# A change to a kernel

A Trainium2 kernel in raw Bass. Each change is traced through the code before it is run; then its result is given, and at the end why.

## The inputs

The reference program's inputs, by name, type and shape:

~~~text
x: float32 [32, 64, 256]
ctx_2048: float32 [32, 64, 256]
mask_BxS2_bk0: bool [32, 64]
g_xattn: float32 [2]
g_ffn: float32 [2]
L0_xattn_Wh: float32 [2, 128, 128]
L0_xattn_wg_w: float32 [256, 256]
L0_xattn_wo_w: float32 [256, 256]
L0_xattn_gn_gamma: float32 [256]
L0_xattn_gn_beta: float32 [256]
L0_ffn_gate_w: float32 [32, 256]
L0_ffn_bias_corr: float32 [32]
L0_ffn_up_w: float32 [32, 128, 256]
L0_ffn_down_w: float32 [32, 256, 128]
L0_ffn_shared_up_w: float32 [512, 256]
L0_ffn_shared_down_w: float32 [256, 512]
L1_ffn_w_gate: float32 [1024, 256]
L1_ffn_w_up: float32 [1024, 256]
L1_ffn_w_down: float32 [256, 1024]
L1_ffn_ln_weight: float32 [1024]
~~~

## The kernel

This version passes the check below. Parts that the changes do not touch are left out, as marked.

~~~python
from contextlib import ExitStack
import concourse.bass as bass
import numpy as np
from concourse import mybir
F32 = mybir.dt.float32
F16 = mybir.dt.float16
BF16 = mybir.dt.bfloat16
U32 = mybir.dt.uint32
I32 = mybir.dt.int32
U8 = mybir.dt.uint8
ALU = mybir.AluOpType
ACT = mybir.ActivationFunctionType
AX = mybir.AxisListType
P = 128
B, S, D = 32, 64, 256
T = B * S
NT = T // P
NP = NT // 2
K = D // P
H, HD = 2, 128
E, G, TOPG, TOPK, CAP = 32, 8, 4, 4, 128
# ... lines 22 to 24 left out
I = 1024
NI = I // P
NG = E // 2
ROUTE_SCALE = 2.5
GN_EPS, LN_EPS, RMS_EPS, Q_EPS = 1e-3, 1e-5, 1e-6, 1e-5
# ... lines 30 to 32 left out
NEG = -1.6e31
SM_SCALE = 1.0 / 16.0
RA, RA_MASK = 25, 22
RA_STARTS = (0, 1, 2, 6, 7, 9, 11, 12, 13, 14, 15, 17, 19, 20, 21, 23, 24)
RB = 16
# ... lines 38 to 41 left out
    def at(self, per=1, plus=0):
        if self.j is None:
            return self.c * per + plus
        assert self.c * per + plus >= 0
        return self.j * (2 * per) + (self.c * per + plus)
# ... lines 47 to 53 left out
        for lag, stage in stages:
# ... lines 55 to 73 left out
def build(nc, a, out):
    with ExitStack() as ctx:
        def sb(name, shape, dt=F32):
            return ctx.enter_context(nc.sbuf_tensor(name, shape, dt))
        def sem(name):
            return ctx.enter_context(nc.semaphore(name))
        psum = ctx.enter_context(nc.psum_tensor("psum", [P, 8, 512], F32))
        xn_dram = nc.dram_tensor("xn_dram", (T, D), F32, kind="Internal").ap()
        ye_dram = nc.dram_tensor("ye_dram", (E * CAP, D), F32, kind="Internal").ap()
        ident = sb("ident", [P, P])
# ... lines 84 to 94 left out
        mscale = sb("mscale", [2, 2])
        mneg1 = sb("mneg1", [2, 1])
# ... lines 97 to 99 left out
        wg = sb("wg", [P, K, D])
        wo = sb("wo", [P, K, D])
# ... lines 102 to 105 left out
        shdn = sb("shdn", [P, NHS, D])
        upT = sb("upT", [P, E, K, P])
        dnT = sb("dnT", [P, E, D])
# ... lines 109 to 118 left out
        x_all = sb("x_all", [P, NT, D])
        ctx_all = sb("ctx_all", [P, NT, D])
        ctxT_all = sb("ctxT_all", [P, K, T])
        big = sb("big", [P, 2, NT * D])
# ... lines 123 to 128 stand in the diff
        ve = sb("ve", [P, 2, 2])
        rs = sb("rs", [P, 2, 2])
        sh = sb("sh", [P, 2, 2])
        bnx = sb("bnx", [P, 2, 2, 6])
        mvx = sb("mvx", [P, 2, 2, 2])
        vex = sb("vex", [P, 2, 2])
        rsx = sb("rsx", [P, 2, 2])
        shx = sb("shx", [P, 2, 2])
        xn = sb("xn", [P, 2, 2, D])
        xnT = sb("xnT", [P, 2, K, 2 * P])
        zr = sb("zr", [P, 2, 2, D])
# ... lines 140 to 157 left out
        eif2 = sb("eif", [P, 2, 2, TOPK])
        oh = wh[:, :, :].rearrange("p h (k e) -> p h k e", k=TOPK)
        mm = sb("mm", [P, 2, E], BF16)
        mcum = sb("mcum", [P, E], BF16)
        wsel = whT[:, :, :].rearrange("p h (k e) -> p h k e", k=TOPK)
        w4 = sb("w4", [P, 2, TOPK])
        wden = sb("wden", [P, 2, 1])
        wrec = sb("wrec", [P, 2, 1])
        wn = sb("wn", [P, 2, TOPK])
        posk = sb("posk", [P, 2, TOPK])
        vald = sb("vald", [P, 2, TOPK])
        dst = sb("dst", [P, 2, TOPK])
# ... lines 170 to 173 left out
        wk_all = sb("wk_all", [P, NT, TOPK])
        dst_all = sb("dst_all", [P, NT, TOPK], I32)
        xe = big[:, 0, 0:8 * D].rearrange("p (s e d) -> p s e d", s=4, e=2)
        xeT = xnT
# ... lines 178 to 184 stand in the diff
        prec = sb("prec", [P, 2, 2])
        prt = sb("prt", [P, 2, 2])
        pT = rh[:, 1, 0:4 * P].rearrange("p (s m) -> p s m", s=2)
        x3n = zr
# ... lines 189 to 223 left out
        wns, wqs = sem("route_weight_steps"), sem("ternary_steps")
# ... lines 225 to 234 left out
        am, at, bd = sem("a_matrix"), sem("a_transposed"), sem("a_blocks")
# ... lines 236 to 244 left out
        ra, pos2, rb, ix2, ia2 = sem("route_a"), sem("positions"), sem("route_b"), sem("slots_ready"), sem("slots_added")
        xg = [sem(f"tokens_gathered{i}") for i in range(8)]
        t3 = [sem(f"xe_transposed{e}") for e in range(2)]
        xeT3, u3, hr3 = sem("xeT_copied"), sem("h_ready"), sem("h_relu")
        h23, yd3, yc3 = sem("h_squared"), sem("ye_ready"), sem("ye_copied")
# ... lines 250 to 255 stand in the diff
        xn5, rs5, qa5, q5, t5, qT5 = sem("x3_normed"), sem("x3_rstd"), sem("x3_absmax"), sem("x3_quant"), sem("xq_transposed"), sem("xqT_copied")
        ga, gu = [sem(f"gate_ready{t}") for t in range(2)], [sem(f"up_ready{t}") for t in range(2)]
        sl, hd = [sem(f"silu_done{t}") for t in range(2)], [sem(f"h_done{t}") for t in range(2)]
        ssd, hwd = [sem(f"h_sumsq{t}") for t in range(2)], [sem(f"hw_done{t}") for t in range(2)]
        hqd, dwn = [sem(f"h_quant{t}") for t in range(2)], [sem(f"down_ready{t}") for t in range(2)]
        ht, hc = sem("hq_transposed"), sem("hqT_copied")
        fo = [sem(f"x4_ready{t}") for t in range(2)]
# ... lines 263 to 267 left out
        def hold(eng, *waits):
            waits = [(s, v) for s, v in waits if not isinstance(v, int) or v > 0]
            if eng.engine in wait_values and any(not isinstance(v, int) for _, v in waits):
                regs = iter(wait_values[eng.engine])
                values = []
                for _, v in waits:
                    if not isinstance(v, int):
                        reg = next(regs)
                        eng.reg_mov(reg, v)
                        v = reg
                    values.append(v)
                eng.wait_ge(half_ok, 1)
                waits = [(s, v) for (s, _), v in zip(waits, values)]
            for s, v in waits:
                eng.wait_ge(s, v)
        def tiles(i, n=2):
            return bass.ds(i.at(2), n)
        def tok(i):
            return bass.ds(i.at(2 * P), 2 * P)
        def xt(i, t):
            return x_all[:, bass.ds(i.at(2, t), 1), :].rearrange("p a d -> p (a d)")
# ... lines 289 to 292 left out
        def bank(b, *shape):
            v = psum[:, b, :]
            if len(shape) == 2:
                return v.rearrange("p (a b) -> p a b", a=shape[0])
            return v
        block = ctx.enter_context(nc.Block())
        @block.sync
        def _(sp):
# ... lines 301 to 305 left out
            sp.dma_start(ident[:, :], a["c_ident"]).then_inc(c_in, 16)
# ... lines 307 to 316 left out
            sp.dma_start(biasc[:, :], a["bias"].to_broadcast([P, E])).then_inc(c_w2, 16)
# ... lines 318 to 339 left out
            run_steps(sp, NG, [(0, store_ye)])
# ... lines 341 to 343 left out
            sp.wait_ge(yc3, NG)
            sp.dma_start(lnw, a["lnw"].to_broadcast([P, I])).then_inc(c_lnw, 16)
            ov = out.rearrange("(n p) d -> p n d", p=P)
            def store_out(i, s):
                hold(sp, (fo[0], i.c + 1), (fo[1], i.c + 1))
# ... lines 349 to 353 left out
        def _(pl):
            pl.memset(mhalf[:, :], -0.5).then_inc(half_ok, 1)
            pl.dma_start(gates[:, :], a["gates"].to_broadcast([P, 4])).then_inc(gates_in, 16)
            pl.dma_start(msk[:, :, :], a["mask"]).then_inc(mask_in, 16)
            pl.memset(ones[:, :], 1.0)
# ... lines 359 to 366 stand in the diff
            pl.memset(idxf[:, :], 0.0)
            pl.memset(bda[:, :, :], 0.0)
            pl.memset(sel[:, :], 1.0).then_inc(half_ok, 1)
# ... lines 370 to 375 left out
            pl.affine_select(out=mscale[:, :], in_=mscale[:, :], compare_op=ALU.is_equal, fill=0.0, base=0,
                             pattern=[[-1, 2]], channel_multiplier=1).then_inc(half_ok, 1)
            def rstd_shift(stats, val, mvb, veb, rsb, sh, eps, done):
                def stage(i, s):
                    hold(pl, (stats, val(i)))
                    pl.tensor_scalar(veb[:, s, :], mvb[:, s, :, 1], eps, None, ALU.add).then_inc(done, 1)
                    pl.tensor_scalar(sh[:, s, :], mvb[:, s, :, 0], -1.0, None, ALU.mult).then_inc(done, 1)
                    hold(pl, (done, i.at(4, 1)))
                    pl.tensor_tensor(rsb[:, s, :], veb[:, s, :], mhalf[:, 0:2], ALU.pow).then_inc(done, 1)
                    hold(pl, (done, i.at(4, 3)))
                    pl.tensor_tensor(sh[:, s, :], sh[:, s, :], rsb[:, s, :], ALU.mult).then_inc(done, 1)
                return stage
            def rstd(stats, val, mvb, veb, rsb, eps, done):
                def stage(i, s):
                    hold(pl, (stats, val(i)))
                    pl.tensor_scalar(veb[:, s, :], mvb[:, s, :, 1], eps, None, ALU.add).then_inc(done, 1)
                    hold(pl, (done, i.at(2, 1)))
                    pl.tensor_tensor(rsb[:, s, :], veb[:, s, :], mhalf[:, 0:2], ALU.pow).then_inc(done, 1)
                return stage
            for n in range(NP):
                rstd(st1, lambda i: i.at(4, 4), mv, ve, rs, LN_EPS, rs1)(Item(n), n % 2)
            def route_weights(i, s):
                hold(pl, (ra, i.at(RA, RA)), (rb, RB * i.c))
                pl.tensor_scalar(wden[:, :, :], wden[:, :, :], 1e-20, None, ALU.add).then_inc(wns, 1)
# ... lines 400 to 402 left out
                pl.tensor_tensor(wn[:, :, :], w4[:, :, :], wrec[:, :, :].to_broadcast([P, 2, TOPK]), ALU.mult)\
                  .then_inc(wns, 1)
                hold(pl, (wns, i.at(4, 3)))
                pl.tensor_scalar(wn[:, :, :], wn[:, :, :], tg[:, 2:3], ROUTE_SCALE, ALU.mult, ALU.mult).then_inc(wns, 1)
            pl.wait_ge(tg_ok, 1)
            run_steps(pl, NP, [
                (4, route_weights), (2, rstd_shift(x2, lambda i: i.at(5, 5), mvx, vex, rsx, shx, LN_EPS, rs2)),
                (0, rstd_shift(sto, lambda i: i.at(4, 4), mv, ve, rs, sh, GN_EPS, rso))])
            for s in range(2):
                pl.wait_ge(xnst[s], 16 * NP // 2)
            def gather_tokens(e):
                def stage(i, s):
                    q = i.c % 4
                    hold(pl, (ia2, NP), (t3[e], i.c - 3))
                    pl.indirect_dma_start(out=xe[:, q, e, :], out_offset=None, in_=xn_dram[:, :],
                                          in_offset=bass.IndirectOffsetOnAxis(ap=tix[:, 2 * i.c + e:2 * i.c + e + 1],
                                                                              axis=0),
                                          bounds_check=T - 1, oob_is_err=False).then_inc(xg[2 * q + e], 16)
                return stage
            run_steps(pl, NG, [(1, gather_tokens(1)), (0, gather_tokens(0))])
            pl.wait_ge(wqs, 3 * NG)
            for s in range(2):
# ... lines 425 to 431 stand in the diff
                            in_offset=bass.IndirectOffsetOnAxis(ap=dst_all[:, 2 * i.c + t, k:k + 1], axis=0),
# ... lines 433 to 440 stand in the diff
                pl.tensor_scalar(msq[:, s, :], sst[:, s, :], 1.0 / I, RMS_EPS, ALU.mult, ALU.add).then_inc(hss, 1)
                hold(pl, (hss, 2 * n + 1))
# ... lines 443 to 451 stand in the diff
                return act.activation(dst_ap, src, func, **kw).then_inc(done, 1)
            ctv = a["ctxT"].rearrange("(k p) t -> p k t", p=P)
            for n in range(NP):
# ... lines 455 to 461 left out
            def p1_v(i, s):
                hold(act, (v1, i.at(1, 1)))
                copy_to(v_all[:, tiles(i), :], bank(1, 2, D), vc1)
            def p1_t(i, s):
                hold(act, (t1, i.at(1, 1)))
                copy_to(xhT_all[:, :, tok(i)], bank(2, K, 2 * P), xhT1)
            def normalise(rsem, src, s, rsb, sh, done, dest, i, *waits):
                hold(act, (rsem, i.at(4, 4)), *waits)
                for t in range(2):
                    act.activation(dest[:, s, t, :], src(t), ACT.Identity, scale=rsb[:, s, t:t + 1],
                                   bias=sh[:, s, t:t + 1]).then_inc(done, 1)
            def z(i, s):
                normalise(rso, lambda t: bank(0, 2, D)[:, t, :], s, rs, sh, z2, zr, i, *slot_free(zt2, i))
            def xn_(i, s):
                normalise(rs2, lambda t: xt(i, t), s, rsx, shx, xn2, xn, i, *slot_free(t2, i),
                          *landed_before(xnst[s], i, s))
            def affine(i, s):
                hold(act, (zt2, i.at(1, 1)), (y2, i.c - 1), (c_w2, 16 * 11))
                for k in range(K):
                    ins = act.activation(tr[:, s, k, :], bank(2, K, 2 * P)[:, k, :], ACT.Identity,
                                         scale=gnp[:, 0, k:k + 1], bias=gnp[:, 1, k:k + 1])
                ins.then_inc(aff, 1)
            def copy_xnT(i, s):
                hold(act, (t2, i.at(1, 1)))
                copy_to(xnT8[:, i.c, :, :], bank(2, K, 2 * P), xnT2)
            def tanh_logits(i, s):
                hold(act, (lg2, i.at(1, 1)), (ra, RA * (i.c - 1) + 1))
                copy_to(lgt[:, :], bank(1)[:, 0:2 * E], lt2, ACT.Tanh, scale=0.5)
            def relu_shared(h):
                def stage(i, s):
                    hold(act, (su2[h], i.c + 1), (sd2, i.c - 1 if i.c < NSH else 0))
                    dest = rh if i.c < NSH else rh_late
                    copy_to(dest[:, s, h * 512:(h + 1) * 512], bank(6 + h), rl2[h], ACT.Relu)
                return stage
            def square_shared(i, s):
                hold(act, (rl2[0], i.c + 1), (rl2[1], i.c + 1))
                dest = rh if i.c < NSH else rh_late
                copy_to(dest[:, s, :], dest[:, s, :], sq2, ACT.Square)
            def token_rows(i, s):
                hold(act, (ra, i.at(RA, RA_MASK)), (ix2, i.c))
                for tt in range(2):
                    act.activation(te[:, tt, :], oh[:, tt, :, :].rearrange("p k e -> p (k e)"), ACT.Copy,
                                   scale=tokid[:, 2 * i.c + tt:2 * i.c + tt + 1]).then_inc(tes, 1)
# ... lines 505 to 514 left out
            def copy_xeT(i, s):
                hold(act, (t3[0], i.at(1, 1)), (t3[1], i.at(1, 1)), *slot_free(u3, i))
                copy_to(xeT[:, s, :, :], bank(2, K, 2 * P), xeT3)
            def square_h(i, s):
                hold(act, (u3, i.at(1, 1)), (h23, i.c - 1))
                copy_to(hr[:, s, 0, :], bank(3)[:, 0:2 * P], hr3, ACT.Relu)
                hold(act, (hr3, i.at(1, 1)), *slot_free(yd3, i))
                copy_to(h2T[:, s, 0, :], hr[:, s, 0, :], h23, ACT.Square)
            act.wait_ge(ia2, NP)
            run_steps(act, NG, [(0, copy_xeT), (1, square_h)])
# ... lines 525 to 531 left out
            for b in range(2):
                act.activation(mnegb[:, :, b, :], msk8[:, :, :], ACT.Identity, scale=mscale[:, b:b + 1],
                               bias=mneg1[:, :]).then_inc(mk, 1)
            def x2n(i, s):
# ... lines 536 to 546 stand in the diff
                hold(act, (pt4, i.c + 1), (ro4, i.c - 1))
                copy_to(pT[:, s, :], bank(4)[:, 0:2 * P], pc4, ACT.Identity, scale=tg[:, 1:2])
            def x3_norm(i, s):
                normalise(rs5, lambda t: xt(i, t), s, rsx, shx, xn5, x3n, i, (q5, 2 * (i.c - 1)))
            def copy_xqT(i, s):
                hold(act, (t5, i.c + 1), (gu[1], i.c - 1), (ga[1], i.c - 1))
                copy_to(xqT[:, s, :, :], bank(4, K, 2 * P), qT5, ACT.Identity, bias=q_down[:, :])
            def silu(t):
                def stage(i, s):
                    hold(act, (ga[t], i.c + 1), (hd[t], i.c), (sd2, NP))
                    act.activation(sg[:, t, :].rearrange("p (b n) -> p b n", b=2), psum[:, 0:2, :], ACT.Silu,
                                   scale=cgu[:, s, 0, t:t + 1]).then_inc(sl[t], 1)
                return stage
            def sumsq(t):
                def stage(i, s):
                    hold(act, (hd[t], i.c + 1), (ssd[1 - t], i.c + (0 if t == 0 else 1)), (hss, 2 * (i.c - 1)))
                    act.activation(sqj, hh[:, s, t, :], ACT.Square, accum_out=sst[:, s, t:t + 1]).then_inc(ssd[t], 1)
                return stage
            def hquant(t):
                def stage(i, s):
                    hold(act, (hsd, 5 * (i.c + 1)), (hwd[t], 2 * (i.c + 1)), (ht, 4 * i.c - 2 + 2 * t))
                    copy_to(hq[:, t, :], hw[:, s, t, :], hqd[t], ACT.Identity, scale=hs1[:, s, 3, t:t + 1],
                            bias=q_up[:, :])
                return stage
            def copy_hqT(c):
                t, b = divmod(c, 2)
                def stage(i, s):
                    hold(act, (ht, 4 * i.c + c + 1), (dwn[t], i.c))
                    copy_to(hqT[:, t, b * 512:(b + 1) * 512], bank(7), hc, ACT.Identity, bias=q_down[:, :])
                return stage
            def load_table(func, n):
                def stage(i, s):
                    hold(act, (tbl, 2 * i.c + n))
# ... lines 580 to 589 stand in the diff
                return pe.matmul(o, l, r, start=first, stop=last, skip_group_check=True)
            pe.wait_ge(half_ok, 5)
            pe.wait_ge(c_in, 16 * 2)
            for h in range(H):
                ins = mm_(bank(0)[:, h * HD:(h + 1) * HD], whT[:, h, :], whT[:, h, :])
            ins.then_inc(gram_ps, 1)
            for h in range(H):
                mm_(bank(3)[0:S, h * S:(h + 1) * S], bda[:, h, 0:S], bda[:, h, 0:S], h == 0, False)
            def p1_v(i, s):
                hold(pe, (c_ct[i.c], 16), (c_in2, 32), (vc1, i.c), (lt2, 1 if i.c == NP - 1 else 0))
                for t in range(2):
                    for h in range(H):
                        ins = mm_(bank(1, 2, D)[:, t, h * HD:(h + 1) * HD],
                                  ctxT_all[:, h, bass.ds((2 * i.c + t) * P, P)], wh[:, h, :])
                ins.then_inc(v1, 1)
            def p1_t(i, s):
                hold(pe, (xh1, i.at(2, 2)), *free(xhT1, i))
                for t in range(2):
                    for k in range(K):
                        ins = pe.transpose(bank(2, K, 2 * P)[:, k, t * P:(t + 1) * P],
                                           xn[:, s, t, k * P:(k + 1) * P], ident[:, :])
                ins.then_inc(t1, 1)
            def p1_p(i, s):
                hold(pe, (xhT1, i.at(1, 1)), *free(ptc1, i))
                for h in range(H):
                    ins = mm_(bank(0, H, 2 * P)[:, h, :], gram[:, h, :], xhT_all[:, h, tok(i)])
                ins.then_inc(pt1, 1)
            def p1_s(i, s):
                hold(pe, (ptc1, i.at(1, 1)), (c_ct[i.c], 16))
                for b in range(4):
                    for h in range(H):
                        ins = mm_(bank(3)[0:S, h * S:(h + 1) * S], ptr[:, s, h, b * S:(b + 1) * S],
                                  ctxT_all[:, h, bass.ds((4 * i.c + b) * S, S)], False, False)
                ins.then_inc(s1, 1)
            def p1_at(i, s):
                if i.c == 0:
                    hold(pe, (am, 4))
                    for h in range(H):
                        ins = pe.transpose(bank(4)[:, h * S:(h + 1) * S], amat[:, h, :], ident[0:S, 0:S])
# ... lines 629 to 671 left out
                def stage(i, s):
                    hold(pe, (xnT2, i.at(1, 1)), (rl2[h], i.c))
                    for n in range(2 * h, 2 * h + 2):
                        for k in range(K):
                            ins = mm_(psum[:, 6 + n // 2, (n % 2) * 256:(n % 2) * 256 + 256],
                                      shup[:, k, n * P:(n + 1) * P], xnT8[:, i.c, k, :], k == 0, k == K - 1)
                    ins.then_inc(su2[h], 1)
                return stage
            def p2_sd(t):
                def stage(i, s):
                    src = rh if i.c < NSH else rh_late
                    hold(pe, (sq2, i.c + 1), (sa2, i.c if i.c < NSH else NSH))
                    for n in range(NHS):
                        ins = mm_(bank(5 if i.c < NSH else i.c - 4, 2, D)[:, t, :],
                                  src[:, s, n * 256 + t * P:n * 256 + (t + 1) * P],
                                  shdn[:, n, :], n == 0, n == NHS - 1)
                    if t == 0:
                        ins.then_inc(sd2, 1)
                return stage
            def p2_pos(i, s):
# ... lines 692 to 697 left out
                mm_(pos[:, E:2 * E], ones[:, :], mcum[:, :], False, True).then_inc(pos2, 1)
# ... lines 699 to 708 left out
            def p3_t(e):
                def stage(i, s):
                    q = i.c % 4
                    hold(pe, (xg[2 * q + e], 16 * (i.c // 4 + 1)), *free(xeT3, i))
                    for k in range(K):
                        ins = pe.transpose(bank(2, K, 2 * P)[:, k, e * P:(e + 1) * P],
                                           xe[:, q, e, k * P:(k + 1) * P], ident[:, :])
                    ins.then_inc(t3[e], 1)
                return stage
            def p3_u(i, s):
                hold(pe, (xeT3, i.at(1, 1)), *free(hr3, i))
                for e in range(2):
                    for k in range(K):
                        w = upT[:, bass.ds(i.at(2, e), 1), k, :]
                        ins = mm_(bank(3)[:, e * P:(e + 1) * P], w.rearrange("p a h -> p (a h)"),
                                  xeT[:, s, k, e * P:(e + 1) * P], k == 0, k == K - 1)
                ins.then_inc(u3, 1)
            def p3_d(i, s):
                hold(pe, (h23, i.at(1, 1)), *slot_free(yc3, i))
                for e in range(2):
                    w = dnT[:, bass.ds(i.at(2, e), 1), :]
                    ins = mm_(bank(s, 2, D)[:, e, :], h2T[:, s, 0, e * P:(e + 1) * P],
# ... lines 731 to 733 left out
            mm_(bank(6)[:, 0:3], onesf[:, :], wabs[:, 0:3]).then_inc(wq_s, 1)
            pe.wait_ge(c_w3, 32)
            run_steps(pe, NG, [(0, p3_t(0)), (0, p3_t(1)), (1, p3_u), (2, p3_d)])
            pe.wait_ge(xeT3, NG)
            pe.wait_ge(hr3, NG)
            for n in range(NSH, NP):
                for h in range(2):
                    p2_su(h)(Item(n), n % 2)
# ... lines 742 to 747 stand in the diff
                    for k in range(K):
                        ins = pe.transpose(bank(4, K, 2 * P)[:, k, t * P:(t + 1) * P],
                                           xn[:, s, t, k * P:(k + 1) * P], ident[:, :])
                ins.then_inc(t4, 1)
            def score(i, s):
                hold(pe, (xT4, i.c + 1), (ex4, i.c))
                for t in range(2):
                    o = bank(5)[:, t * P:(t + 1) * P]
                    mm_(o, sel[:, :], mnegb[:, bass.ds(2 * i.c + t, 1), :, :].rearrange("p n a m -> p (n a m)"),
                        True, False)
                    for k in range(K):
                        ins = mm_(o, xnT[:, s, k, t * P:(t + 1) * P],
# ... lines 760 to 766 stand in the diff
            def read(i, s):
                hold(pe, (pc4, i.c + 1), (x34, 8 * i.c - 4), (rl2[0], NP), (c_ctx2, 16 if i.c >= NSH else 0))
                for t in range(2):
                    ins = mm_(bank(6, 2, D)[:, t, :], pT[:, s, t * P:(t + 1) * P],
# ... lines 771 to 777 stand in the diff
                                  xq16[:, s, t, k * P:(k + 1) * P, 0], ident16[:, :])
                ins.then_inc(t5, 1)
            def project(w, t, *before):
                def stage(i, s):
                    hold(pe, (qT5, i.c + 1), (sa2, NP if w else 0), *[(b[0], min(i.c + b[1], NP)) for b in before])
                    for b in range(2):
                        for k in range(K):
                            ins = mm_(psum[:, 2 * w + b, :], xqT[:, s, k, t * P:(t + 1) * P],
                                      q_w[:, w, k * I + b * 512:k * I + (b + 1) * 512], k == 0, k == K - 1)
                    ins.then_inc((gu if w else ga)[t], 1)
                return stage
            def hqt(c):
                t, b = divmod(c, 2)
                def stage(i, s):
                    hold(pe, (hqd[t], i.c + 1), (hc, 4 * i.c + c), (rl2[1], NP))
                    for n in range(4):
                        ins = mm_(bank(7)[:, n * P:(n + 1) * P],
                                  hq16[:, t, (4 * b + n) * P:(4 * b + n + 1) * P, 0], ident16[:, :])
                    ins.then_inc(ht, 1)
                return stage
            def down(t, *before):
                def stage(i, s):
                    hold(pe, (hc, 4 * i.c + 2 * t + 2), (fo[t], i.c), *[(b[0], min(i.c + b[1], NP)) for b in before])
                    for c in range(NI):
                        ins = mm_(bank(t)[:, 0:D], hqT[:, t, c * P:(c + 1) * P],
                                  q_w[:, 2, c * D:(c + 1) * D], c == 0, c == NI - 1)
                    ins.then_inc(dwn[t], 1)
                return stage
            pe.wait_ge(c_ctx, 16)
            pe.wait_ge(mk, 2)
# ... lines 808 to 817 stand in the diff
                def __init__(self, s_, i, per, n=0):
                    self.s, self.i, self.per, self.n = s_, i, per, n
                def __call__(self, ins):
                    self.n += 1
                    return ins.then_inc(self.s, 1)
                def sync(self, but=0):
                    hold(dve, (self.s, self.i.at(self.per, self.n - but)))
                def end(self):
                    assert self.n == self.per, (self.n, self.per)
            def stats(c, src, s, bnb, mvb):
                for t in range(2):
                    c(dve.bn_stats(bnb[:, s, t, :], src(t)))
                for t in range(2):
                    c.sync(1 - t)
                    c(dve.bn_aggr(mvb[:, s, t, :], bnb[:, s, t, :]))
            dve.wait_ge(half_ok, 1)
            def p1_stats(i, s):
                hold(dve, (c_x[i.c], 16))
                c = Chain(st1, i, 4)
                stats(c, lambda t: xt(i, t), s, bn, mv)
                c.end()
            def normalise(rsem, src, s, i, mvb, rsb, done, dest, *waits):
                hold(dve, (rsem, i.at(2, 2)), *waits)
                for t in range(2):
                    dve.tensor_scalar(dest[:, s, t, :], src(t), mvb[:, s, t, 0:1], rsb[:, s, t:t + 1],
                                      ALU.subtract, ALU.mult).then_inc(done, 1)
            def xtile(i):
                return lambda t: xt(i, t)
            def p1_norm(i, s):
                normalise(rs1, xtile(i), s, i, mv, rs, xh1, xn, (st1, i.at(4, 4)), *slot_free(t1, i))
# ... lines 848 to 850 left out
            def a_matrix(i, s):
# ... lines 852 to 854 left out
                dve.tensor_tensor(amat[:, :, 0:S], bank(3)[0:S, 0:H * S].rearrange("p (h t) -> p h t", h=H),
                                  dn[:, :, :], ALU.mult).then_inc(am, 1)
                dve.wait_ge(am, 1)
                dve.scalar_tensor_tensor(amat[:, :, S:2 * S], amat[:, :, 0:S], -1.0, amat[:, :, 0:S],
                                         ALU.mult, ALU.max).then_inc(am, 1)
# ... lines 860 to 876 left out
            def wy(i, s):
                hold(dve, (aff, i.at(1, 1)), (w2, i.at(1, 1)), *slot_free(y2, i))
                dve.scalar_tensor_tensor(wyT[:, s, :, :], bank(3, K, 2 * P), 0.0, tr[:, s, :, :],
                                         ALU.max, ALU.mult).then_inc(wy2, 1)
            def x1(part):
                def stage(i, s):
                    c = Chain(x2, i, 5, (0, 1, 3)[part])
                    if part == 0:
                        hold(dve, (y2, i.at(1, 1)))
                        c(dve.scalar_tensor_tensor(x_all[:, tiles(i), :], bank(4, 2, D), tg[:, 0:1],
                                                   x_all[:, tiles(i), :], ALU.mult, ALU.add))
                        return
                    for tt in range(2):
                        if part == 1:
                            if tt == 0:
                                c.sync()
                            c(dve.bn_stats(bnx[:, s, tt, :], xt(i, tt)))
                        else:
                            if tt == 0:
                                c.sync()
                            c(dve.bn_aggr(mvx[:, s, tt, :], bnx[:, s, tt, :]))
                return stage
            def shared(i, s):
                hold(dve, (sd2, i.at(1, 1)))
                dve.scalar_tensor_tensor(x_all[:, tiles(i), :], bank(5 if i.c < NSH else i.c - 4, 2, D), tg[:, 2:3],
                                         x_all[:, tiles(i), :], ALU.mult, ALU.add).then_inc(sa2, 1)
# ... lines 903 to 963 left out
            def route_b(part):
                def stage(i, s):
# ... lines 966 to 986 left out
                    if part >= 3:
                        for r in range(4 * part - 12, 4 * part - 8):
                            c(dve.tensor_scalar(ck[:, r, :], iota_c[:, :], posk[:, r // TOPK, r % TOPK:r % TOPK + 1],
                                                None, ALU.is_equal))
                    assert c.n == (*RB_STARTS, RB)[part + 1]
                return stage
            def add_slots(i, s):
                hold(dve, (ix2, i.at(1, 1)), *free(ia2, i))
                total = tix if i.c == NP - 1 else idxf
                dve.tensor_tensor(total[:, :], bank(1)[:, 2 * E:3 * E], idxf[:, :], ALU.add).then_inc(ia2, 1)
# ... lines 997 to 1005 left out
            def copy_y(i, s):
                st = landed_before(yst[s], i, s)
                hold(dve, (yd3, i.at(1, 1)), *st)
                dve.tensor_copy(yr[:, s, :, :], bank(s, 2, D)).then_inc(yc3, 1)
            dve.tensor_copy(ident16[:, :], ident[:, :]).then_inc(id16, 1)
            dve.wait_ge(wq_s, 1)
            dve.tensor_scalar(wmean[:, :], bank(6)[:, 0:3], 1.0 / (I * D), Q_EPS, ALU.mult, ALU.max).then_inc(wq_r, 1)
            dve.wait_ge(wq_r, 1)
            dve.reciprocal(winv[:, :], wmean[:, :]).then_inc(wq_r, 1)
            dve.tensor_scalar(wdown[:, :], wmean[:, 2:3], 1.0 / 127.0, tg[:, 3:4], ALU.mult, ALU.mult).then_inc(wq_r, 1)
            dve.wait_ge(wq_r, 3)
            def ternary(i, s):
                n = K * I // NG
                cols = bass.ds(i.at(n), n)
                v = wraw[:, :, cols]
                c = Chain(wqs, i, 3)
                c(dve.tensor_tensor(v, v, winv[:, :, None].to_broadcast([P, 3, n]), ALU.mult))
                c.sync()
                c(dve.tensor_scalar(v, v, ROUND, ROUND + 1.0, ALU.add, ALU.min))
                c.sync()
# ... lines 1026 to 1041 stand in the diff
                    c(dve.bn_aggr(mv[:, s, t, :], bn[:, s, t, :]))
                    c.end()
                return stage
            def late_shared(i, s):
                if 1 <= i.c < 1 + NP - NSH:
# ... lines 1047 to 1062 stand in the diff
                    c(dve.scalar_tensor_tensor(xt(i, t), bank(6, 2, D)[:, t, :], prt[:, s, t:t + 1], xt(i, t),
                                               ALU.mult, ALU.add))
                c.sync()
                stats(c, xtile(i), s, bnx, mvx)
                c.end()
            def x3_absmax(i, s):
                hold(dve, (xn5, 2 * (i.c + 1)))
                dve.tensor_reduce(amx[:, s, :], x3n[:, s, :, :], AX.X, ALU.max, apply_absolute_value=True)\
                   .then_inc(qa5, 1)
            def x_scale(i, s):
                hold(dve, (qa5, i.c + 1))
                c = Chain(xsc, i, 3)
                c(dve.tensor_scalar(qc[:, s, :], amx[:, s, :], Q_EPS, 1.0 / 127.0, ALU.max, ALU.mult))
                c.sync()
                c(dve.reciprocal(qs[:, s, :], qc[:, s, :]))
                c(dve.tensor_tensor(cgu[:, s, :, :], qc[:, s, None, :].to_broadcast([P, 2, 2]),
                                    wmean[:, 0:2, None].to_broadcast([P, 2, 2]), ALU.mult))
                c.end()
            def x3_quant(i, s):
                hold(dve, (xsc, i.at(3, 3)), *slot_free(t5, i))
                for t in range(2):
                    dve.tensor_scalar(xq[:, s, t, :], x3n[:, s, t, :], qs[:, s, t:t + 1], ROUND_16, ALU.mult, ALU.add)\
                       .then_inc(q5, 1)
            def h_(t):
                def stage(i, s):
                    hold(dve, (gu[t], i.c + 1), (sl[t], i.c + 1), (ssd[t], i.c - 1))
                    dve.scalar_tensor_tensor(hh[:, s, t, :].rearrange("p (b n) -> p b n", b=2), psum[:, 2:4, :],
                                             cgu[:, s, 1, t:t + 1], sg[:, t, :].rearrange("p (b n) -> p b n", b=2),
                                             ALU.mult, ALU.mult).then_inc(hd[t], 1)
                return stage
            def hw_(t):
                def stage(i, s):
                    hold(dve, (hd[t], i.c + 1), (hqd[t], i.c - 1), (c_lnw, 16))
                    dve.tensor_tensor(hw[:, s, t, :], hh[:, s, t, :], lnw[:, :], ALU.mult).then_inc(hwd[t], 1)
                    hold(dve, (hwd[t], 2 * i.c + 1))
                    dve.tensor_reduce(ham[:, s, t:t + 1], hw[:, s, t, :], AX.X, ALU.max, apply_absolute_value=True)\
                       .then_inc(hwd[t], 1)
                return stage
            def hscale(i, s):
                hold(dve, (hss, 2 * (i.c + 1)), (hwd[0], 2 * (i.c + 1)), (hwd[1], 2 * (i.c + 1)),
                     (hqd[0], i.c - 1), (hqd[1], i.c - 1))
                c = Chain(hsd, i, 5)
                c(dve.tensor_tensor(hs1[:, s, 0, :], ham[:, s, :], rq[:, s, :], ALU.mult))
                c.sync()
                c(dve.tensor_scalar(hs1[:, s, 1, :], hs1[:, s, 0, :], Q_EPS, None, ALU.max))
                c(dve.tensor_scalar(hs1[:, s, 4, :], hs1[:, s, 0, :], Q_EPS, wdown[:, :], ALU.max, ALU.mult))
# ... lines 1109 to 1111 left out
                c(dve.scalar_tensor_tensor(hs1[:, s, 3, :], hs1[:, s, 2, :], 127.0, rq[:, s, :], ALU.mult, ALU.mult))
                c.end()
            def final(t):
                def stage(i, s):
                    hold(dve, (dwn[t], i.c + 1), (hsd, 5 * (i.c + 1)))
                    dve.scalar_tensor_tensor(xt(i, t), bank(t)[:, 0:D], hs1[:, s, 4, t:t + 1], xt(i, t),
# ... lines 1118 to 1125 stand in the diff
    expo = idx[None, :] - idx[:, None]
    d = np.where(expo[None] <= 0, gam[:, None, None] ** np.minimum(expo, 0)[None], np.float32(0)).astype(np.float32)
    d = d / np.sqrt(d.sum(axis=-1))[:, None, :]
    return np.ascontiguousarray((d / np.sqrt(np.float32(HD))).astype(np.float32).transpose(1, 0, 2))
def kernel(**inputs):
# ... lines 1131 to 1136 left out
    def blocks(w, rows=P):
        return cont(w.reshape(-1, rows, w.shape[-1]).transpose(1, 0, 2))
    feeds = {
        "x": cont(v["x"].reshape(T, D)),
        "ctx": cont(v["ctx_2048"].reshape(T, D)),
        "ctxT": cont(v["ctx_2048"].reshape(T, D).T),
# ... lines 1143 to 1176 left out
~~~

## The check

Each version is built for the chip and then run in the instruction-level simulator with its race detector on. The run must end, and the outputs must be finite and agree with the reference within bounds. A version can fail by a data race, a semaphore race, a deadlock, NaN or inf, wrong values, a read of memory that it has not written, or a refusal by the build. The simulator fills memory that was never written with NaN and refuses most reads of bytes that still belong to an earlier tile.

## Change 1, to the kernel above

~~~diff
--- before.py
+++ after.py
@@ -123,6 +123,7 @@
         v_all = big[:, 0, :].rearrange("p (n d) -> p n d", n=NT)
         xhT_all = big[:, 1, :].rearrange("p (k t) -> p k t", k=K)
         gath = big[:, 0, :].rearrange("p (s r d) -> p s r d", s=2, r=8)
+        diag = big[:, 1, 0:4 * TOPK * P].rearrange("p (s t k m) -> p s t k m", s=2, t=2, k=TOPK)
         wraw = big[:, :, :].rearrange("p a n -> p (a n)")[:, 2 * NT * D - 3 * K * I:].rearrange("p (w n) -> p w n", w=3)
         bn = sb("bn", [P, 2, 2, 6])
         mv = sb("mv", [P, 2, 2, 2])
@@ -178,7 +179,6 @@
         hr = zr
         h2T = tr
         yr = rh[:, :, 0:2 * D].rearrange("p s (t d) -> p s t d", t=2)
-        smx = sb("smx", [P, 2, 2])
         nmx = sb("nmx", [P, 2, 2])
         pexp = rh[:, 0, 0:4 * P].rearrange("p (s t m) -> p s t m", s=2, t=2)
         psumr = sb("psumr", [P, 2, 2])
@@ -250,6 +250,7 @@
         yst = [sem(f"ye_stored{i}") for i in range(2)]
         gin = [[sem(f"rows_gathered{i}_{r}") for r in range(2)] for i in range(2)]
         c4 = [sem(f"combined{t}") for t in range(2)]
+        dgs, cmb = [sem(f"weight_diag{t}") for t in range(2)], [sem(f"rows_summed{t}") for t in range(2)]
         rs4, xn4 = sem("x2_rstd"), sem("x2_normed")
         t4, xT4, sc4, mx4, ex4 = sem("x2_transposed"), sem("x2T_copied"), sem("scores4"), sem("scores_max"), sem("exp_done")
         pt4, pc4, ro4, x34 = sem("p_transposed"), sem("pT_copied"), sem("read_out"), sem("x3_stats")
@@ -359,8 +360,8 @@
             pl.memset(onesf[:, :], 1.0)
             pl.memset(mround[:, :], -ROUND)
             pl.memset(mone[:, :], -1.0)
-            pl.memset(mscale[:, :], -NEG)
-            pl.memset(mneg1[:, :], NEG)
+            pl.memset(mscale[:, :], -NEG * SM_SCALE)
+            pl.memset(mneg1[:, :], NEG * SM_SCALE)
             pl.memset(q_up[:, :], ROUND_16)
             pl.memset(q_down[:, :], -1536.0)
             pl.memset(mcum[:, :], 0.0)
@@ -425,7 +426,7 @@
                 pl.wait_ge(yst[s], 16 * NG // 2)
             def rows(t, part):
                 def stage(i, s):
-                    hold(pl, (c4[t], 6 * (i.c - 2) + 4))
+                    hold(pl, (cmb[t], i.c - 1))
                     for k in range(2 * part, 2 * part + 2):
                         pl.indirect_dma_start(
                             out=gath[:, s, t * TOPK + k, :], out_offset=None, in_=ye_dram[:, :],
@@ -433,8 +434,8 @@
                             bounds_check=E * CAP - 1, oob_is_err=False).then_inc(gin[s][t], 16)
                 return stage
             def x2_rstd(i, s):
-                hold(pl, (c4[0], 6 * (i.c + 1)), (c4[1], 6 * (i.c + 1)))
-                rstd_shift(c4[1], lambda i: 6 * (i.c + 1), mv, ve, rs, sh, LN_EPS, rs4)(i, s)
+                hold(pl, (c4[0], 3 * (i.c + 1)), (c4[1], 3 * (i.c + 1)))
+                rstd_shift(c4[1], lambda i: 3 * (i.c + 1), mv, ve, rs, sh, LN_EPS, rs4)(i, s)
             def h_rstd(i, s):
                 n = i.c
                 hold(pl, (ssd[0], n + 1), (ssd[1], n + 1), (hsd, 5 * (n - 1)))
@@ -443,9 +444,8 @@
                 pl.tensor_tensor(rq[:, s, :], msq[:, s, :], mhalf[:, 0:2], ALU.pow).then_inc(hss, 1)
             pl.wait_ge(rb, RB * NP)
             run_steps(pl, NP, [
-                (1, rows(0, 1)), (2, x2_rstd), (1, rows(1, 0)),
-                (3, rstd_shift(x34, lambda i: i.at(8, 8), mvx, vex, rsx, shx, LN_EPS, rs5)), (5, h_rstd),
-                (1, rows(1, 1)), (0, rows(0, 0))])
+                (3, rstd_shift(x34, lambda i: i.at(8, 8), mvx, vex, rsx, shx, LN_EPS, rs5)), (1, rows(1, 0)), (5, h_rstd), (0, rows(0, 0)), (0, rows(0, 1)), (1, x2_rstd),
+                (0, rows(1, 1))])
         @block.scalar
         def _(act):
             def copy_to(dst_ap, src, done, func=ACT.Copy, **kw):
@@ -536,11 +536,11 @@
                 normalise(rs4, lambda t: xt(i, t), s, rs, sh, xn4, xn, i, (t4, i.c - 1))
             def copy_x2T(i, s):
                 hold(act, (t4, i.c + 1), (sc4, i.c - 1))
-                copy_to(xnT[:, s, :, :], bank(4, K, 2 * P), xT4)
+                copy_to(xnT[:, s, :, :], bank(4, K, 2 * P), xT4, scale=SM_SCALE)
             def exps(i, s):
-                hold(act, (mx4, 2 * (i.c + 1)), (pt4, i.c - 1))
-                for t in range(2):
-                    ins = act.activation(pexp[:, s, t, :], bank(5)[:, t * P:(t + 1) * P], ACT.Exp, scale=SM_SCALE,
+                hold(act, (mx4, i.c + 1), (pt4, i.c - 1))
+                for t in range(2):
+                    ins = act.activation(pexp[:, s, t, :], bank(5)[:, t * P:(t + 1) * P], ACT.Exp,
                                          bias=nmx[:, s, t:t + 1], accum_out=psumr[:, s, t:t + 1])
                 ins.then_inc(ex4, 1)
             def copy_pT(i, s):
@@ -580,10 +580,10 @@
                     act.activation(table[:, :], mround[:, :], func).then_inc(tbl, 1)
                 return stage
             run_steps(act, NP, [
-                (2, copy_xqT), (4, copy_hqT(0)), (4, hquant(1)), (0, x2n), (2, silu(0)), (4, copy_hqT(1)),
-                (0, copy_x2T), (3, sumsq(1)), (0, load_table(ACT.Exp, 0)), (1, x3_norm), (4, copy_hqT(2)),
-                (2, sumsq(0)), (0, exps), (4, copy_hqT(3)), (0, copy_pT), (0, load_table(ACT.Silu, 1)),
-                (3, hquant(0)), (2, silu(1))])
+                (1, load_table(ACT.Exp, 0)), (1, copy_x2T), (2, x3_norm), (5, hquant(1)), (5, copy_hqT(1)),
+                (3, sumsq(0)), (5, copy_hqT(2)), (1, exps), (2, copy_xqT), (4, hquant(0)), (1, copy_pT),
+                (1, load_table(ACT.Silu, 1)), (5, copy_hqT(3)), (2, silu(0)), (3, sumsq(1)), (0, x2n),
+                (4, copy_hqT(0)), (2, silu(1))])
         @block.tensor
         def _(pe):
             def mm_(o, l, r, first=True, last=True):
@@ -742,6 +742,15 @@
             for n in range(NSH, NP):
                 for tt in (1, 0):
                     p2_sd(tt)(Item(n), n % 2)
+            def rows_sum(t):
+                def stage(i, s):
+                    hold(pe, (gin[s][t], 16 * TOPK * (i.c // 2 + 1)), (dgs[t], i.c + 1),
+                         (c4[1 - t], 3 * (i.c - 1 + t) + 1))
+                    for k in range(TOPK):
+                        ins = mm_(bank(5)[:, 2 * P:4 * P], diag[:, s, t, k, :], gath[:, s, t * TOPK + k, :],
+                                  k == 0, k == TOPK - 1)
+                    ins.then_inc(cmb[t], 1)
+                return stage
             def x2t(i, s):
                 hold(pe, (xn4, 2 * (i.c + 1)), (pc4, i.c), (qT5, i.c - 1))
                 for t in range(2):
@@ -760,7 +769,7 @@
                                   ctxT_all[:, k, bass.ds(2 * i.c * P + t * P, P)], False, k == K - 1)
                 ins.then_inc(sc4, 1)
             def pt(i, s):
-                hold(pe, (ex4, i.c + 1), (xT4, i.c + 1))
+                hold(pe, (ex4, i.c + 1), (xT4, i.c + 1), (qT5, i.c))
                 for t in range(2):
                     ins = pe.transpose(bank(4)[:, t * P:(t + 1) * P], pexp[:, s, t, :], ident[:, :])
                 ins.then_inc(pt4, 1)
@@ -771,7 +780,7 @@
                               ctx_all[:, bass.ds(2 * i.c + t, 1), :].rearrange("p a d -> p (a d)"))
                 ins.then_inc(ro4, 1)
             def xqt(i, s):
-                hold(pe, (q5, 2 * (i.c + 1)), (pc4, min(i.c + 2, NP)))
+                hold(pe, (q5, 2 * (i.c + 1)), (xT4, min(i.c + 2, NP)), (pc4, i.c + 1))
                 for t in range(2):
                     for k in range(K):
                         ins = mm_(bank(4, K, 2 * P)[:, k, t * P:(t + 1) * P],
@@ -808,10 +817,10 @@
             pe.wait_ge(wqs, 3 * NG)
             pe.wait_ge(id16, 1)
             run_steps(pe, NP, [
-                (4, hqt(0)), (3, project(1, 1, (hd[0], 1))), (2, project(0, 0, (sl[1], 0))), (4, hqt(1)), (0, x2t),
-                (2, project(1, 0, (hd[1], 0))), (5, down(1, (sl[0], 4))), (4, hqt(2)), (0, score),
-                (4, down(0, (sl[0], 3))), (4, hqt(3)), (0, pt),
-                (2, project(0, 1, (sl[0], 1), (fo[0], -1), (fo[1], -2))), (0, read), (1, xqt)])
+                (3, project(1, 0, (hd[1], 0))), (5, hqt(0)), (3, project(0, 1, (sl[0], 1))), (0, rows_sum(0)),
+                (5, hqt(1)), (1, x2t), (6, down(1, (sl[1], 4))), (3, project(1, 1, (hd[0], 1))), (1, score),
+                (5, hqt(2)), (5, down(0, (sl[1], 3))), (2, xqt), (0, rows_sum(1)), (5, hqt(3)), (1, pt),
+                (2, project(0, 0, (sl[1], 0), (fo[0], -2), (fo[1], -3))), (1, read)])
         @block.vector
         def _(dve):
             class Chain:
@@ -1026,16 +1035,18 @@
                 c(dve.tensor_scalar(q_w[:, :, cols], v, ROUND - 1.0, ROUND, ALU.max, ALU.subtract))
                 c.end()
             run_steps(dve, NG, [(1, ternary), (3, copy_y)])
+            def weight_diag(t):
+                def stage(i, s):
+                    hold(dve, (cmb[t], i.c - 1), (rb, RB * NP), (wqs, 3 * NG))
+                    dve.tensor_tensor(diag[:, s, t, :, :], ident[:, None, :].to_broadcast([P, TOPK, P]),
+                                      wk_all[:, 2 * i.c + t, :, None].to_broadcast([P, TOPK, P]), ALU.mult)\
+                       .then_inc(dgs[t], 1)
+                return stage
             def combine(t):
                 def stage(i, s):
-                    c = Chain(c4[t], i, 6)
-                    hold(dve, (gin[s][t], 16 * TOPK * (i.c // 2 + 1)))
-                    for k in range(TOPK):
-                        if k > 0:
-                            c.sync()
-                        w = wk_all[:, bass.ds(2 * i.c + t, 1), k:k + 1].rearrange("p a b -> p (a b)")
-                        c(dve.scalar_tensor_tensor(xt(i, t), gath[:, s, t * TOPK + k, :], w, xt(i, t),
-                                                   ALU.mult, ALU.add))
+                    c = Chain(c4[t], i, 3)
+                    hold(dve, (cmb[t], i.c + 1))
+                    c(dve.tensor_tensor(xt(i, t), bank(5)[:, 2 * P:4 * P], xt(i, t), ALU.add))
                     c.sync()
                     c(dve.bn_stats(bn[:, s, t, :], xt(i, t)))
                     c.sync()
@@ -1047,16 +1058,14 @@
                     shared(Item(NSH + i.c - 1), s)
             def smax(i, s):
                 hold(dve, (sc4, i.at(1, 1)), *slot_free(x34, i, 8))
-                dve.tensor_reduce(smx[:, s, :], bank(5)[:, 0:2 * P].rearrange("p (t m) -> p t m", t=2), AX.X, ALU.max)\
-                   .then_inc(mx4, 1)
-                hold(dve, (mx4, i.at(2, 1)))
-                dve.tensor_scalar(nmx[:, s, :], smx[:, s, :], -SM_SCALE, None, ALU.mult).then_inc(mx4, 1)
+                dve.tensor_reduce(nmx[:, s, :], bank(5)[:, 0:2 * P].rearrange("p (t m) -> p t m", t=2), AX.X, ALU.max,
+                                  negate=True).then_inc(mx4, 1)
             def x3(i, s):
                 hold(dve, (ex4, i.at(1, 1)))
                 c = Chain(x34, i, 8)
                 c(dve.reciprocal(prec[:, s, :], psumr[:, s, :]))
                 c.sync()
-                c(dve.scalar_tensor_tensor(prt[:, s, :], smx[:, s, :], NEG / 2, prec[:, s, :], ALU.is_gt, ALU.mult))
+                c(dve.scalar_tensor_tensor(prt[:, s, :], nmx[:, s, :], -NEG / 2 * SM_SCALE, prec[:, s, :], ALU.is_lt, ALU.mult))
                 c.sync()
                 hold(dve, (ro4, i.at(1, 1)))
                 for t in range(2):
@@ -1118,8 +1127,9 @@
                                              ALU.mult, ALU.add).then_inc(fo[t], 1)
                 return stage
             run_steps(dve, NP, [
-                (0, late_shared), (2, x3), (4, h_(1)), (4, hw_(1)), (0, combine(0)), (3, h_(0)), (6, final(1)), (1, smax), (4, hscale),
-                (5, final(0)), (2, x3_absmax), (2, x_scale), (2, x3_quant), (0, combine(1)), (3, hw_(0))])
+                (6, hw_(0)), (4, x3), (5, h_(0)), (6, hw_(1)), (2, combine(0)), (4, x3_absmax), (4, x_scale),
+                (4, x3_quant), (3, smax), (8, final(1)), (6, hscale), (5, h_(1)), (7, final(0)), (0, weight_diag(0)),
+                (1, weight_diag(1)), (2, combine(1)), (1, late_shared)])
 def decay_masks():
     gam = (1.0 - 2.0 ** (-5.0 - np.arange(H, dtype=np.float32))).astype(np.float32)
     idx = np.arange(S, dtype=np.float32)
~~~

### Trace

**1. Hunks, in order.**
- `diag` = big[:,1,0:2048], fp32 views [s,t,k,128].
- `smx` is removed.
- New semaphores `dgs[2]`, `cmb[2]`.
- `mscale`/`mneg1` are multiplied by 1/16.
- `rows` waits `cmb[t]`. `x2_rstd` counts `c4` in threes.
- The Pool order changes.
- `copy_x2T` gets scale 1/16. `exps` loses its scale and waits `mx4 >= i+1`.
- The ACT order changes.
- `rows_sum` matmuls go into bank 5, columns 256:512.
- `pt` gains `qT5 >= i`. `xqt` waits `xT4`, `pc4`.
- The PE order changes.
- `weight_diag` is added. `combine` becomes one add plus two stats ops.
- `smax` writes `nmx` with `negate=True`. `x3` tests `nmx`.
- The DVE order changes.

**2. Aliasing of `diag`.** `wraw` is the last 6144 of 8192 elements of `big`, so it covers big[:,1,0:2048]. `weight_diag` holds `(wqs, 3 * NG)`, so every ternary op is complete. Slot reuse holds `cmb[t] >= i-1`, which means `rows_sum(t)(i-2)` finished. For i=0 and 1 nothing is needed; for i=7 the value is 6. `wk_all` is covered by `(rb, RB * NP)`. Other views of `big` in left-out lines cannot be seen.

**3. Gather slots.** `rows(t)(i)` overwrites the slot of i-2 and waits `cmb[t] >= i-1`. Four DMAs of 16 per tile and slot give 64; i=6 needs 64*4=256. Can DMAs of i+2 satisfy the wait of i? They need `cmb[t] >= i+1`, after `rows_sum(t)(i)` has consumed, so no. Rows skipped by the bounds check, if any, would keep earlier finite contents (`v_all`, `xe`, `wraw`).

**4. Bank 5, columns 256:512.** `rows_sum(0)(i)` waits `c4[1] >= 3(i-1)+1`, the add of `combine(1)(i-1)`. `rows_sum(1)(i)` waits `c4[0] >= 3i+1`. For i=0: none, then 1; for i=3: 7, then 10; for i=7: 19, then 22. Each write follows the reader. Accumulation groups of `score` and `rows_sum` are each whole within a stage, and PE matmuls complete in order, so clearing of `has_written` bits harms neither. Earlier `shared` reads of bank 5 are covered by `(sa2, NSH)` in the late `p2_sd`.

**5. Same bank, different columns.** Can PE write 256:512 while `smax(n-1)` or `exps(n-1)` reads 0:256? PE step n has `score(n-1)`, then `rows_sum(1)(n)`, and its wait on `combine(0)(n)` is met before `smax(n-1)` in DVE step n+2. No wait separates them. The Trainium skill's PSUM page calls this a collision on hardware, by bank and quadrant. The bytes are disjoint, so whether it counts here depends on the detector's granularity, which the printed lines do not decide. `add_slots` reads `bank(1)[:, 2 * E:3 * E]` while `tanh_logits` reads `bank(1)[:, 0:2 * E]`, showing bank sharing in the base, though the separating waits are partly left out. This stays open as the main risk.

**6. Bank 4.** PE order in step n is `x2t(n-1)`, `xqt(n-2)`, `pt(n-1)`. `x2t(i)` needs `pc4 >= i`, after `pt(i-1)`. `xqt(i)` follows `x2t(i+1)` and waits `xT4 >= min(i+2,8)`. `pt(i)` follows `xqt(i-1)` and waits `qT5 >= i`. At i=7 `xqt` waits 8 on both. Closed by these lines.

**7. Banks 0 to 3 and 7.** `project(0,0)(i)` follows `down(0)(i-3)` and `down(1)(i-4)`; its waits are `fo[0] >= i-2`, `fo[1] >= i-3`, `sl[1] >= i`, exact. `project(0,1)(i)` waits `sl[0] >= i+1`. `down(1)(i)` follows `project(0,1)(i+3)` and waits `sl[1] >= i+4`; `down(0)(i)` waits `sl[1] >= i+3`. Banks 2 and 3 wait `hd[1] >= i`, then `hd[0] >= i+1`. Bank 7 keeps `hc >= 4i+c`.

**8. SBUF slots under the new lags.**
- `hs1`: `final(1)(i-2)` is at DVE step i+6 and stands before `hscale(i)`; `final(0)(i-2)` is at i+5.
- `cgu`: `h_(1)(i-2)` is at i+3, before `x_scale(i)` at i+4, and had waited for `silu`.
- `hh`: `hw_(i-2)` at i+4 precedes `h_(i)` at i+5; `ssd >= i-1` covers ACT.
- `nmx`: `slot_free(x34, i, 8)` implies `x3(i-2)`, hence `exps(i-2)`. `psumr` follows through `mx4`.
- `rs`, `sh`: `x2_rstd(i)` needs `rows_sum(1)(i)`, which PE issues after `x2t(i-1)`, which waited for `x2n(i-1)`.
- `rsx`: `x3(i)` needs `read(i)`, after `xqt(i-1)`, which needed `x3_norm(i-1)`.
- Late `shared` into x_all: PE waited `sa2` = 8 at step 3, before `rows_sum(0)(6)`.

**9. Deadlock, start.** Pool step 0 issues `rows(0,*)(0)` and `rows(1,1)(0)`; `rows(1,0)(0)` comes in step 1 without waiting on anything unfinished. `weight_diag` runs in DVE steps 0 and 1, `combine(0)(0)` in step 2. `rows_sum(1)(0)` then sees `c4[0]` = 1. PE step 3 needs `sa2` = 8, from `late_shared` in DVE step 3, whose predecessors need only PE step 1.

**10. Deadlock, middle.** Take i=2: ACT step 6 `copy_hqT(0)(2)` needs `hqt(0)(2)` in PE step 7, after `project(1,0)(4)`. That needs `copy_xqT(4)`, earlier in ACT step 6, and `h_(1)(3)` in DVE step 8. DVE step 8 needs PE step 6 work up to `down(0)(1)`, and `x3_norm(4)`, early in ACT step 6. `x2n(6)` in ACT step 6 needs `combine(1)(6)` in DVE step 8 and Pool step 7 `x2_rstd(6)`; neither needs later ACT work. `hquant(0)(2)` needs `hscale(2)`, DVE step 8, and `h_rstd(2)`, Pool step 7. No cycle. The tail drops stages and clips waits with `min`.

**11. Arithmetic.** Scores and mask are both scaled by 1/16, a power of two, so masked and unmasked sums keep their meaning. `nmx` = -max; `nmx < -NEG/2/16` equals max > NEG/2/16. `exps` adds the bias directly. The diag matmul is fp32 and equals the weighted sum of four rows; the add has one PSUM input. `ACT.Copy` with a scale is also used in `token_rows`. `negate=True` is a builder argument on which the Trainium skill does not say anything.

**12. Weighing.** Byte-level ordering, counts, values and progress all close. The riskiest new access is `rows_sum` in bank 5; its own columns are closed by `(c4[1 - t], 3 * (i.c - 1 + t) + 1)`, while bank-level sharing with `smax` and `exps` remains unordered. The forecast is a pass, with a bank conflict report as the main alternative.

Verdict before the run: it passes the check (chance of passing: 70 in 100).

### Result

The version failed with a data race.

~~~text
PsumBankConflict: PSUM bank conflict (core 0): PE WRITE(psum) and the earlier DVE READ(psum) both use PSUM bank 5, partitions 0-31, and nothing orders them: the earlier instruction is DVE instruction #567 and engine PE is only synchronized with DVE instructions through #565.
Prior Instruction I-5069 : DVE TensorTensor wait:S[rows_summed0]>=2 out=[dt.float32@x_all_set+512:[[4096, 128], [1, 256]]] in=[dt.float32@psum_set+2816:[[4096, 128], [1, 256]], dt.float32@x_all_set+512:[[4096, 128], [1, 256]]] op=AluOpType.add  update:S[combined0]++1
Current Instruction I-3087 :  PE Matmult wait:S[x2T_copied]>=1 out=[dt.float32@psum_set+2560:[[4096, 128], [1, 128]]] in=[dt.bfloat16@shup_set:[[2048, 2], [1, 128]], dt.bfloat16@sel_set:[[128, 2], [1, 128]]] start_tensor_calc=True stop_tensor_calc=False tile_size=(32, 128) tile_position=(0, 0) 
~~~

## Trying a fix

The prior read is `combine(0)(1)`: it waits `rows_summed0` >= 2 and adds into `x_all_set+512`, tile 2. The PE write is the first matmul of `score(0)`, waiting `x2T_copied` >= 1. PE step 1 issues `rows_sum(0)(1)`, then `score(0)`, whose waits reach only `combine(1)(0)`. The bytes are disjoint, but the conflict is judged by bank. Step 5 raised that rule for another pair: `rows_sum(1)(n)` against `smax(n-1)` and `exps(n-1)`, equally unordered. Placing the sums in bank 5, columns 256:512, set both off. The repair must let each PE write follow every earlier reader. The other banks are taken by this pipeline, so `score` has to wait for the add of the next item's `combine(0)`, and `rows_sum` for `exps`, which follows `smax`.

~~~diff
--- before.py
+++ after.py
@@ -746,5 +746,5 @@
                 def stage(i, s):
                     hold(pe, (gin[s][t], 16 * TOPK * (i.c // 2 + 1)), (dgs[t], i.c + 1),
-                         (c4[1 - t], 3 * (i.c - 1 + t) + 1))
+                         (c4[1 - t], 3 * (i.c - 1 + t) + 1), (ex4, i.c - 1 + t))
                     for k in range(TOPK):
                         ins = mm_(bank(5)[:, 2 * P:4 * P], diag[:, s, t, k, :], gath[:, s, t * TOPK + k, :],
@@ -760,5 +760,5 @@
                 ins.then_inc(t4, 1)
             def score(i, s):
-                hold(pe, (xT4, i.c + 1), (ex4, i.c))
+                hold(pe, (xT4, i.c + 1), (ex4, i.c), (c4[0], 3 * min(i.c + 1, NP - 1) + 1))
                 for t in range(2):
                     o = bank(5)[:, t * P:(t + 1) * P]
~~~

Bank 5 becomes one chain: `rows_sum(0)(n)`, `combine(0)(n)`, `score(n-1)`, `smax(n-1)`, `exps(n-1)`, `rows_sum(1)(n)`, `combine(1)(n)`. PE and DVE already issue in that order. The new risk is deadlock: `combine(0)(n)` in DVE step n+2 needs PE work only up to `project(1,0)(n-3)` and `rows_sum(0)(n)`, before `score(n-1)`; `exps(n-1)` needs `hqt(2)(n-5)`, before `rows_sum(1)(n)`. The last `score` clips at 22 of 24. A hidden fault elsewhere remains possible. Chance of passing: 85 in 100.

The patched version passed the check.

The pass confirms that the two added waits order bank 5 for the detector and that no deadlock follows. It was not run on a chip. The patch cures the fault and keeps the change. It gives up the overlap of `score` with the add of `combine(0)`, and of `rows_sum(1)` with `smax` and `exps`. No run tested the `ex4` wait alone. For `rows_sum(0)` it repeats what the preceding `rows_sum(1)` on PE already waited for.

## Why change 1 failed

The rule that decides is the PSUM page's: accesses by two engines are kept apart by bank and quadrant, so disjoint columns do not separate them. Before change 1 `combine` read `gath` in SBUF and did not touch bank 5, and `score` waited on `ex4` for the bank's earlier readers. A chip could be harmed: overlapping accesses raise `PSUM_COLLISION`, and colliding readers mostly get wrong data.

The trace in hindsight. Step 5 came near but examined only `rows_sum` writes against `smax` and `exps` reads. No step paired `score` writes with the `combine` read, although step 4 treated both uses of the bank. Step 5 then left the matter to "the detector's granularity, which the printed lines do not decide". The PSUM page cited in that step says to guard by bank and quadrant. Walking PE step 1, `rows_sum(0)` of item 1, `x2t` and `score` of item 0, shows no wait that reaches `c4[0]` at 4, the add of item 1, before the write.

Step 4's "Each write follows the reader" holds for its own columns only, and step 12 forecast a pass with an unordered bank still open. Step 10 stops short where it says that DVE step 8 needs PE step 6 work "up to `down(0)(1)`": `combine(1)(6)` in that DVE step waits for `rows_sum(1)(6)`, which PE issues after `down(0)(1)` and `xqt(4)`. Its conclusion of no cycle still holds.

The pairing that step 5 did make was a sound finding: `rows_sum(1)` of item n could write before `smax` and `exps` of item n-1 had read. The patched version does not have it, because the `ex4` wait covers both, `exps` having waited for `mx4`. The same wait orders a pair that no step made, the ACT read in `exps` of item n-1 and the DVE read in `combine(1)` of item n, since `combine(1)` waits for `rows_sum(1)`. The PSUM page counts two reads by different engines as a collision too.

To carry over. When a change puts a second use into free columns of a PSUM bank, pair every access of either use with every access of the other that a different engine makes in the same quadrant, reads against reads included. Require that waits, directly or through a chain, order each pair, since disjoint columns do not separate engines within a bank and quadrant.
